# A change to a kernel

A Trainium2 kernel in raw Bass. Each change is traced through the code before it is run; then its result is given, and at the end why.

## The inputs

From the reference program:

~~~python
kernel_name = 'mk_decoder_postln_d1_seqx_r8_706f54'
~~~

The reference program's inputs, by name, type and shape:

~~~text
x: float32 [4, 512, 128]
ctx_1024: float32 [4, 77, 128]
L0_attn_W_in: float32 [642, 128]
L0_attn_conv_w: float32 [384, 1, 4]
L0_attn_conv_b: float32 [384]
L0_attn_A_log: float32 [2]
L0_attn_dt_bias: float32 [2]
L0_attn_D_skip: float32 [2]
L0_attn_W_out: float32 [128, 256]
L0_xattn_Wq: float32 [128, 128]
L0_xattn_bq: float32 [128]
L0_xattn_Wk: float32 [128, 128]
L0_xattn_bk: float32 [128]
L0_xattn_Wv: float32 [128, 128]
L0_xattn_bv: float32 [128]
L0_xattn_Wo: float32 [128, 128]
L0_xattn_bo: float32 [128]
L0_ffn_router_w: float32 [8, 128]
L0_ffn_w1: float32 [8, 256, 128]
L0_ffn_v1: float32 [8, 256, 128]
L0_ffn_w2: float32 [8, 256, 128]
~~~

## The kernel

This version passes the check below. Parts that the changes do not touch are left out, as marked.

~~~python
from contextlib import ExitStack
import numpy as np
import concourse.bass as bass
from concourse import mybir
F32 = mybir.dt.float32
F32R = mybir.dt.float32r
U32 = mybir.dt.uint32
ALU = mybir.AluOpType
ACT = mybir.ActivationFunctionType
AX = mybir.AxisListType
P = 128
NB, L, D = 4, 512, 128
NT = L // P
NS = 64
NC = 3
TAPS = 4
NH = 2
HA, DH, G, J = 16, 8, 4, 4
S = 77
E, FC = 8, 2
U = E * FC
# ... lines 22 to 27 left out
IDENT, TRI, LAST, ONES, MQ, MK, KEEP, IND, SELC, IOTA = 0, 128, 256, 384, 512, 513, 514, 515, 531, 539
# ... lines 29 to 48 left out
def decoder_kernel(nc, x_feat, x_tok, ctx_feat, small, cst, bo_row, w_in, w_out, wq, wk, wv, wo,
                   router, w1, v1, w2, out):
    with ExitStack() as ctx:
        def sb(name, shape, dt=F32):
            return ctx.enter_context(nc.sbuf_tensor(name, shape, dt))
        def sem(name):
            return ctx.enter_context(nc.semaphore(name))
# ... lines 56 to 67 left out
        wr = sb("wr", [P, E])
        w1H = sb("w1H", [P, 2, E * FC * P], F32R)
        w1L = sb("w1L", [P, 2, E * FC * P], F32R)
        w2s = sb("w2s", [P, E * FC, D])
        ident = con[:, IDENT:IDENT + P]
# ... lines 73 to 76 left out
        sel = sb("sel", [P, HA + E], F32R)
# ... lines 78 to 80 left out
        sc = sb("sc", [P, NB, 4, NT * NH])
# ... lines 82 to 86 left out
        scb = sb("scb", [P, 4, NT * NH])
# ... lines 88 to 90 left out
        xs = sb("xs", [P, NC, L])
# ... lines 92 to 95 left out
        res = [sb(f"res{k}", [P, NT, D]) for k in range(3)]
# ... lines 97 to 107 left out
        pr = sb("pr", [P, 2, J, L])
        rsum = sb("rsum", [P, L])
        att = sb("att", [P, L])
        x2 = sb("x2", [P, NB, NT, D])
        x2H = sb("x2H", [P, L], F32R)
        x2L = sb("x2L", [P, L], F32R)
        lg = sb("lg", [P, 6, NT, E])
        lmx = sb("lmx", [P, 4, NT])
# ... lines 116 to 127 stand in the diff
        wkH, wkL, cxH, cxL = qst[:, 0, :], qst[:, 1, :], qst[:, 2, 0:NB * S], qst[:, 3, 0:NB * S]
        cx = res[0][:, :, :].rearrange("p t d -> p (t d)")[:, 0:NB * S]
# ... lines 130 to 143 stand in the diff
        M = [ctx.enter_context(nc.psum_tensor(f"moe{i}", [P, 512], F32)) for i in range(3)]
        Y = ctx.enter_context(nc.psum_tensor("moe_y", [P, 512], F32))
        ld_x, ld_tok, ld_late, ld_ctx, ld_w, ld_c, ld_moe = (sem(n) for n in (
            "ld_x", "ld_tok", "ld_late", "ld_ctx", "ld_w", "ld_c", "ld_moe"))
        c_low, stored = sem("c_low"), sem("stored")
        su = {n: sem(f"su_{n}") for n in (
            "high", "low", "taps", "dt_p", "dt_x", "dt_neg", "dt_exp", "log1p", "dt", "dta", "aexp",
            "cs_p", "cs", "end_p", "end_d", "end_exp", "end_w", "total", "key_p", "key32", "keyH",
# ... lines 152 to 166 stand in the diff
            if k <= 0:
                return
            v = counts[name] * b + k
            if not isinstance(v, int):
                if alone:
                    v = eng.to_reg(v)
                    eng.wait_ge(ld_c, 32)
                eng.wait_ge(done[name], v)
            elif v > 0:
                eng.wait_ge(done[name], v)
# ... lines 177 to 184 stand in the diff
            sp.dma_start(con[:, :], cst).then_inc(ld_c, 16)
            sp.dma_start(sm[:, :], small).then_inc(ld_c, 16)
            sp.dma_start(xf, x_feat).then_inc(ld_x, 16)
            sp.dma_start(cx, ctx_feat).then_inc(ld_ctx, 16)
            sp.dma_start(wqk[:, 1, :], wk).then_inc(ld_ctx, 16)
            sp.dma_start(wqk[:, 0, :], wq).then_inc(ld_ctx, 16)
            sp.dma_start(wvs[:, :], wv).then_inc(ld_ctx, 16)
            sp.dma_start(wout[:, :, :], w_out).then_inc(ld_late, 16)
            sp.dma_start(bo[:, :], bo_row).then_inc(ld_late, 16)
            sp.dma_start(wos[:, :], wo).then_inc(ld_late, 16)
            sp.dma_start(wr[:, :], router).then_inc(ld_late, 16)
            sp.dma_start(w1s[:, 0, :], w1).then_inc(ld_moe, 16)
            sp.dma_start(w1s[:, 1, :], v1).then_inc(ld_moe, 16)
            sp.dma_start(w2s[:, :, :], w2).then_inc(ld_moe, 16)
            def load_tokens(b):
                reach(sp, "res0", b - 1, 1)
                sp.dma_start(xt[:, :, :], x_tok[:, b, :, :]).then_inc(ld_tok, 16)
# ... lines 202 to 208 stand in the diff
                sp.dma_start(out[:, b, :, :], x2[:, b, :, :]).then_inc(stored, 16)
            load_tokens(0)
            lower_c(0)
            with sp.Fori(1, NB) as b:
# ... lines 213 to 216 left out
            sp.wait_ge(stored, 16 * NB)
        @block.tensor
        def _(pe):
# ... lines 220 to 223 left out
            def setup():
                pe.wait_ge(ld_x, 16)
                pe.wait_ge(ld_w, 16)
                for t in range(NB * NT):
                    mm = pe.matmul(F[0][:, NH * t:NH * t + NH], xf[:, t * P:(t + 1) * P],
                                   win[:, WDT:WDT + NH], start=True, stop=True)
                mm.then_inc(su["dt_p"], 1)
# ... lines 231 to 234 left out
                pe.matmul(F[2][:, 0:NB * NT * NH].rearrange("p (b c) -> p b c", b=NB), last,
                          sc[:, :, 0, :], start=True, stop=True).then_inc(su["end_p"], 1)
# ... lines 237 to 243 left out
                for b in range(NB):
                    mm = pe.matmul(M[0][0:S, b * D:(b + 1) * D], cx[:, b * S:(b + 1) * S], wvs[:, :],
                                   start=True, stop=True)
                mm.then_inc(su["val_p"], 1)
            def unit(m, u):
                e, f = divmod(u, FC)
# ... lines 250 to 282 stand in the diff
                        col = scb[:, 0, NH * c + h:NH * c + h + 1]
                        mm = pe.matmul(F[1 + h][:, c * P:(c + 1) * P], col.to_broadcast([P, P]), ident,
                                       start=True, stop=True)
# ... lines 286 to 297 stand in the diff
                    mm = pe.transpose(F[1][:, c * NS:(c + 1) * NS], xs[0:NS, 2, c * P:(c + 1) * P], ident[0:NS, 0:NS])
                mm.then_inc(done["btT"], 1)
# ... lines 300 to 302 left out
                for c in range(NT):
                    mm = pe.matmul(F[2][:, c * P:(c + 1) * P], xs[0:NS, 2, c * P:(c + 1) * P],
                                   clow[:, c * P:(c + 1) * P], start=True, stop=True)
                mm.then_inc(done["gdot"], 1)
# ... lines 307 to 309 left out
                for h in range(NH):
                    for c in range(NT - 1):
                        mm = pe.matmul(F[(1, 3)[h]][0:NS, c * P:(c + 1) * P], bw[:, h, c, :],
                                       xtok(h, c), start=True, stop=True)
                    mm.then_inc(done["upd"], 1)
                for h in range(NH):
                    reach(pe, "m_r", b, 4 * h + 4)
                    reach(pe, "csd_r", b, h + 1)
                    for c in range(NT):
                        o = F[(0, 2)[h]][:, c * P:(c + 1) * P]
                        mm = pe.matmul(o, xtok(h, c), dd[:, h, c * P:(c + 1) * P],
                                       start=True, stop=(c == 0))
                        if c:
                            reach(pe, "s_r", b, NH * c if c < NT - 1 else 6)
# ... lines 324 to 329 stand in the diff
                        mm = pe.matmul(F[1][:, t * D:(t + 1) * D], y1[:, h, t * P:(t + 1) * P],
                                       wout[:, h, :], start=(h == 0), stop=(h == NH - 1))
                mm.then_inc(done["wout_d"], 1)
                units(m, AT_NORM1)
                reach(pe, "norm0", b, 4)
                for t in range(NT):
                    mm = pe.transpose(F[3][:, t * P:(t + 1) * P], x1[:, t, :], ident)
                mm.then_inc(done["x1T"], 1)
                reach(pe, "x1h", b, 1)
                reach(pe, "x1l", b, 1)
# ... lines 340 to 348 stand in the diff
                        reach(pe, "tmax", b, i - 3)
# ... lines 350 to 356 stand in the diff
                                      smHL[:, t, :, :].rearrange("p k h -> p (k h)"), ident)
                mm.then_inc(done["mT"], 1)
                reach(pe, "mt_r", b, 1)
                def scores(p):
                    reach(pe, "prob", b, p)
                    for i in range(2):
                        h = 2 * p + i
                        pe.matmul(F[i][0:S, :], kst[:, h, :], qst[:, h // J, :], start=True, stop=False)
                        mm = pe.matmul(F[i][0:S, :], sel[:, h:h + 1].to_broadcast([P, S]), mt[:, :], start=False, stop=True)
                    mm.then_inc(done["ksc"], 1)
# ... lines 367 to 373 stand in the diff
                                           start=(g == 0), stop=(g == G - 1))
# ... lines 375 to 419 stand in the diff
            pe.wait_ge(su["moeH"], 2)
            pe.wait_ge(su["moeL"], 2)
# ... lines 422 to 427 stand in the diff
        @block.scalar
        def _(act):
            def setup():
                act.wait_ge(ld_w, 16)
                act.activation(winH[:, WZ:WX], win[:, WZ:WX], ACT.Copy, scale=0.5).then_inc(su["high"], 1)
                act.activation(winH[:, WX:WDT], win[:, WX:WDT], ACT.Copy).then_inc(su["high"], 1)
                act.wait_ge(ld_x, 16)
                act.activation(xfH[:, :], xf[:, :], ACT.Copy).then_inc(su["high"], 1)
                act.wait_ge(ld_c, 32)
                act.activation(aexp[:, :], sm[:, ALOG:ALOG + NH], ACT.Exp).then_inc(su["aexp"], 1)
                act.wait_ge(su["dt_neg"], 1)
                act.activation(dtx[:, 1, :], dtx[:, 1, :], ACT.Exp).then_inc(su["dt_exp"], 1)
                act.wait_ge(su["end_d"], 1)
                act.activation(sc[:, :, 2, :], sc[:, :, 2, :], ACT.Exp).then_inc(su["end_exp"], 1)
                act.wait_ge(su["end_p"], 1)
                act.activation(sc[:, :, 3, :], F[2][:, 0:NB * NT * NH].rearrange("p (b c) -> p b c", b=NB),
                               ACT.Exp).then_inc(su["total"], 1)
                act.wait_ge(ld_ctx, 64)
                act.activation(cxH, cx, ACT.Copy).then_inc(su["high"], 1)
                act.activation(wkH, wqk[:, 1, :], ACT.Copy).then_inc(su["high"], 1)
                act.activation(wqH[:, :], wqk[:, 0, :], ACT.Copy).then_inc(su["high"], 1)
# ... lines 449 to 454 left out
                act.wait_ge(su["taps"], 1)
            def setup_experts():
# ... lines 457 to 473 stand in the diff
                    reach(act, "conv", b - 1, 9)
                    act.activation(raw[:, i, TAPS - 1:], F[i][:, :], ACT.Copy).then_inc(done["raw_c"], 1)
                    reach(act, "xs_r", b - 1, 3)
                    act.activation(acc[:, i, :], F[i][:, :], ACT.Identity,
                                   bias=cwh[:, NC * TAPS + i:NC * TAPS + i + 1],
# ... lines 479 to 482 left out
                    act.activation(gz[:, h, :], F[(3, 0)[h]][:, :], ACT.Tanh).then_inc(done["tanh_z"], 1)
                for h in range(NH):
# ... lines 485 to 501 stand in the diff
                for g in range(G):
                    reach(act, "qdot", b, g + 1)
# ... lines 504 to 515 stand in the diff
                        reach(act, "pv", b, g - 1)
# ... lines 517 to 546 stand in the diff
        @block.vector
        def _(dve):
            def f32(ap):
                return ap.bitcast(F32)
            def over(ap, n):
                return ap.unsqueeze(1).broadcast_to([ap.shape[0], n, ap.shape[1]])
            def log1p():
                u, s, z, r = dtx[:, 1, :], dtx[:, 2, :], dtx[:, 3, :], dtx[:, 4, :]
                steps = [0]
                def then(i):
                    i.then_inc(su["log1p"], 1)
                    steps[0] += 1
                    dve.wait_ge(su["log1p"], steps[0])
# ... lines 560 to 569 left out
            def setup():
# ... lines 571 to 602 left out
                dve.tensor_tensor(sc[:, :, 2, :], F[2][:, 0:NB * NT * NH].rearrange("p (b c) -> p b c", b=NB),
                                  sc[:, :, 0, :], ALU.subtract).then_inc(su["end_d"], 1)
                dve.wait_ge(su["end_exp"], 1)
                dve.tensor_tensor(sc[:, :, 2, :], sc[:, :, 2, :], sc[:, :, 1, :], ALU.mult).then_inc(su["end_w"], 1)
                dve.wait_ge(su["high"], 6)
                dve.tensor_tensor(cxL, cx, f32(cxH), ALU.subtract).then_inc(su["low"], 1)
                dve.tensor_tensor(wkL, wqk[:, 1, :], f32(wkH), ALU.subtract).then_inc(su["low"], 1)
                dve.tensor_tensor(wqL[:, :], wqk[:, 0, :], f32(wqH[:, :]), ALU.subtract).then_inc(su["low"], 1)
                for g in range(G):
# ... lines 612 to 616 left out
                    dve.scalar_tensor_tensor(kst0, f32(kH), con[:, MK:MK + 1], k32,
                                             ALU.mult, ALU.add).then_inc(su["keyS"], 1)
                    dve.wait_ge(su["keyS"], g + 1)
                    dve.tensor_scalar(kc[:, :, g, :], kst0.rearrange("p (b s) -> p b s", b=NB),
                                      con[:, KEEP:KEEP + 1], None, ALU.mult).then_inc(su["key_in"], 1)
                dve.wait_ge(su["val_p"], 1)
                dve.tensor_copy(vc[:, :, :], M[0][0:S, :].rearrange("p (b d) -> p b d", b=NB)).then_inc(su["val_in"], 1)
            def unit(m, u):
                a, k = M[2 * u % 3], M[(2 * u + 1) % 3]
                reach(dve, "tanh_m", m, u + 1)
                dve.scalar_tensor_tensor(mt_u[:, u % 2, :], mt_u[:, u % 2, :], 1.0, a[:, :],
# ... lines 628 to 641 stand in the diff
                    reach(dve, f"stat{k}", b, t + 1, alone=True)
                    dve.bn_aggr(mv[:, k, t, :], bst[:, k, t, :]).then_inc(done[f"mv{k}"], 1)
            def normalise(k, b, out):
                reach(dve, f"mv{k}", b, NT)
                reach(dve, f"rstd{k}", b, 1)
                for t in range(NT):
# ... lines 648 to 662 stand in the diff
                            reach(dve, "conv", b, NC * (s - 1) + i + 1)
                        dve.scalar_tensor_tensor(acc[:, i, :], raw[:, i, k:k + L], cwh[:, TAPS * i + k:TAPS * i + k + 1],
                                                 acc[:, i, :], ALU.mult, ALU.add).then_inc(done["conv"], 1)
                for h in range(NH):
# ... lines 667 to 673 stand in the diff
                    for c in range(NT):
                        dve.tensor_scalar(dd[:, h, c * P:(c + 1) * P], F[1 + h][:, c * P:(c + 1) * P],
                                          scb[:, 0, NH * c + h:NH * c + h + 1], 0.0,
# ... lines 677 to 687 stand in the diff
                        dve.tensor_scalar(bw[:, h, c, :], F[1][:, c * NS:(c + 1) * NS],
                                          scb[:, 2, NH * c + h:NH * c + h + 1], None, ALU.mult).then_inc(done["bw_r"], 1)
                reach(dve, "gdot", b, 1)
                dve.tensor_tensor(gm[:, :].rearrange("p (c q) -> p c q", c=NT),
                                  F[2][:, :].rearrange("p (c q) -> p c q", c=NT), over(tri, NT),
                                  ALU.mult).then_inc(done["gm_r"], 1)
                units(m, AT_SCAN)
                reach(dve, "gm_r", b, 1)
                for h in range(NH):
                    reach(dve, "dec", b, h + 1)
                    for c in range(NT):
                        q = slice(c * P, (c + 1) * P)
                        dve.scalar_tensor_tensor(dd[:, h, q], dd[:, h, q], scb[:, 1, NH * c + h:NH * c + h + 1],
                                                 gm[:, q], ALU.mult, ALU.mult).then_inc(done["m_r"], 1)
                for c in range(NT - 1):
                    for h in range(NH):
# ... lines 704 to 707 left out
                        else:
                            reach(dve, "s_r", b, NH * (c - 1) + h + 1)
                            i = dve.scalar_tensor_tensor(st[:, h, c, :], st[:, h, c - 1, :],
                                                         scb[0:NS, 3, NH * c + h:NH * c + h + 1], new,
                                                         ALU.mult, ALU.add)
                        i.then_inc(done["s_r"], 1)
                for h in range(NH):
# ... lines 715 to 720 stand in the diff
                                  xt[:, :, :], ALU.add).then_inc(done["res0"], 1)
                statistics(0, b)
                units(m, AT_NORM1)
                normalise(0, b, x1)
                reach(dve, "x1h", b, 1)
                dve.tensor_tensor(x1L[:, :], F[3][:, :], f32(x1H[:, :]), ALU.subtract).then_inc(done["x1l"], 1)
                for g in range(G):
                    reach(dve, "q32_r", b, g + 1)
                    dve.tensor_copy(qst[:, g, :], q32[:, g % 2, :]).then_inc(done["qh_r"], 1)
# ... lines 730 to 737 stand in the diff
                reach(dve, "tmax", b, NT * G)
                dve.tensor_copy(smH[:, :, :], smax[:, :, :]).then_inc(done["msplit"], 1)
# ... lines 740 to 754 stand in the diff
                units(m, AT_NORM2)
                normalise(1, b, res[1])
                reach(dve, "x2h", b, 1)
# ... lines 758 to 776 stand in the diff
                then(dve.tensor_tensor(lg[:, 2, :, :], lg[:, 1, :, :], per_expert(lmx[:, 2, :]), ALU.mult), alone=True)
                for t in range(NT):
                    dve.max(top[:, t, :], lg[:, 2, t, :]).then_inc(done["topv"], 1)
                for t in range(NT):
                    reach(dve, "topv", b, t + 1, alone=True)
                    dve.max_index(topi[:, t, :], top[:, t, :], lg[:, 2, t, :]).then_inc(done["topv"], 1)
                reach(dve, "topv", b, 2 * NT)
                then(dve.tensor_copy(topf[:, :, :], topi[:, :, :]))
                then(dve.tensor_tensor(lmx[:, 1, :], top[:, :, 0], top[:, :, 1], ALU.add))
                then(dve.reciprocal(lmx[:, 3, :], lmx[:, 1, :]))
                iota = con[:, IOTA:IOTA + E]
                for t in range(NT):
                    dve.tensor_scalar(lg[:, 3, t, :], iota, topf[:, t, 0:1], None, ALU.is_equal).then_inc(done["topv"], 1)
                for t in range(NT):
                    reach(dve, "topv", b, 2 * NT + t + 1)
                    dve.scalar_tensor_tensor(lg[:, 3, t, :], iota, topf[:, t, 1:2], lg[:, 3, t, :],
                                             ALU.is_equal, ALU.add).then_inc(done["topv"], 1)
# ... lines 794 to 806 stand in the diff
        @block.gpsimd
        def _(pool):
            def setup():
                pool.memset(half[:, :], -0.5).then_inc(su["half"], 1)
                pool.memset(raw[:, :, 0:TAPS - 1], 0.0).then_inc(su["zero"], 1)
# ... lines 812 to 821 stand in the diff
                pool.wait_ge(su["moeH"], 1)
                pool.tensor_scalar(w1s[:, 0, :], w1s[:, 0, :], 0.5, None, ALU.mult).then_inc(su["half"], 1)
                pool.wait_ge(su["half"], 2)
# ... lines 825 to 835 stand in the diff
                        unit(m, u)
            def deviation(k, b):
                reach(pool, f"mv{k}", b, NT, alone=True)
                pool.tensor_scalar(rstd[:, k, 0, :], mv[:, k, :, 1], EPS, None, ALU.add).then_inc(done[f"eps{k}"], 1)
                reach(pool, f"eps{k}", b, 1)
# ... lines 841 to 856 stand in the diff
                units(m, AT_CONV)
                pool.wait_ge(c_low, 16 * (b + 1))
                for h in range(NH):
                    reach(pool, "ecs_r", b, h + 1)
                    pool.tensor_tensor(ecs[:, h, :], clow[:, :], ecs[:, h, :], ALU.mult).then_inc(done["csd_r"], 1)
                units(m, AT_SCAN)
# ... lines 863 to 881 stand in the diff
            pool.wait_ge(ld_late, 64)
            setup_experts()
            front(0, None)
            with pool.Fori(1, NB) as b:
# ... lines 886 to 892 stand in the diff
    a = {k: np.asarray(v) for k, v in inputs.items()}
    heads = np.arange(HA).reshape(G, J)
    stacked = (heads[:, :, None] * DH + (np.arange(32) % DH)[None, None, :]).reshape(-1)
    packed = (heads.T[:, :, None] * DH + np.arange(DH)[None, None, :]).reshape(-1)
    x = a["x"].reshape(NB * L, D)
# ... lines 898 to 933 left out
~~~

## The check

Each version is built for the chip and then run in the instruction-level simulator with its race detector on. The run must end, and the outputs must be finite and agree with the reference within bounds. A version can fail by a data race, a semaphore race, a deadlock, NaN or inf, wrong values, a read of memory that it has not written, or a refusal by the build. The simulator fills memory that was never written with NaN and refuses most reads of bytes that still belong to an earlier tile.

## Change 1, to the kernel above

~~~diff
--- before.py
+++ after.py
@@ -116,12 +116,8 @@
         top = sb("top", [P, NT, 8])
         topi = sb("topi", [P, NT, 8], U32)
         topf = sb("topf", [P, NT, 8])
-        cH = sb("cH", [P, NT, E], F32R)
-        cHL = sb("cHL", [P, NT, 2, E])
-        ct = sb("ct", [P, L], F32R)
-        cb = sb("cb", [P, E, L])
-        mt_u = sb("moe_u", [P, 2, L])
-        mt_h = sb("moe_h", [P, 2, L])
+        stage = sb("stage", [P, 8, L])
+        mt_u, mt_h, ye = stage[:, 0:2, :], stage[:, 2:5, :], stage[:, 5:7, :]
         xf = x2[:, :, :, :].rearrange("p b t d -> p (b t d)")
         win = gz[:, :, :].rearrange("p h l -> p (h l)")[:, 0:642]
         wqk = dd
@@ -130,14 +126,13 @@
         k32 = x1[:, :, :].rearrange("p t d -> p (t d)")[:, 0:NB * S]
         kst0 = res[1][:, :, :].rearrange("p t d -> p (t d)")[:, 0:NB * S]
         kH = x1H[:, 0:NB * S]
-        w1s = cb[:, :, :].rearrange("p e l -> p (e l)").rearrange("p (w k) -> p w k", w=2)
+        w1s = stage[:, :, :].rearrange("p e l -> p (e l)").rearrange("p (w k) -> p w k", w=2)
         y1 = acc
         ecs = pr[0:NS, 0, 0:NH, :]
         clow = pr[0:NS, 0, NH, :]
         gm = x2c = rsum
         q32 = dd
         x1bo = res[0]
-        yt = att
         def xtok(h, c):
             return raw[:, h, TAPS - 1 + c * P:TAPS - 1 + (c + 1) * P]
         F = [ctx.enter_context(nc.psum_tensor(f"front{i}", [P, 512], F32)) for i in range(4)]
@@ -152,15 +147,15 @@
             "keyS", "key_in", "val_p", "val_in", "zero", "sel", "moeH", "moeL", "half")}
         counts = dict(
             proj=5, csb=2, xtT=2, btT=1, gdot=1, upd=2, ydot=2, wout_d=1, x1T=1, qdot=4, tsc=16,
-            mT=1, ksc=8, pv=4, wo_d=1, x2T=1, logit=1, cT=1, cbd=8, ab=2 * U, w2d=U, yT=1,
+            mT=1, ksc=8, pv=4, wo_d=1, x2T=1, logit=1, ab=2 * U, w2d=U,
             raw_c=3, tap0=3, tanh_c=3, tanh_z=2, ecs_r=2, dec=2, xtok_r=2, x1h=1, q32_r=4, mt_r=1,
-            prob=8, attb_r=1, x2h=1, x2c_r=1, lexp=1, ct_r=1, cbs=8, tanh_m=U, yt_r=1,
+            prob=8, attb_r=1, x2h=1, x2c_r=1, lexp=1, tanh_m=U, ye_r=E,
             conv=9, xs_r=3, gz_r=2, dd_r=8, bw_r=6, gm_r=1, m_r=8, s_r=6, y1_r=2,
-            res0=1, res1=1, res2=1, stat0=4, stat1=4, stat2=4, mv0=4, mv1=4, mv2=4,
+            res0=1, res1=1, stat0=4, stat1=4, stat2=4, mv0=4, mv1=4, mv2=4,
             norm0=4, norm1=4, norm2=4, x1l=1, qh_r=4, qst_r=4, tmax=16, msplit=3,
-            att_r=1, rs_r=1, x2l=1, lgv=13, topv=16, moe_u=U, moe_h0=U,
-            copies=9, kept=1, csd_r=2, yg_r=2, bo_r=1, eps0=1, eps1=1, eps2=1, rstd0=1, rstd1=1, rstd2=1,
-            moe_h=U,
+            att_r=1, rs_r=1, x2l=1, lgv=10, topv=16, moe_u=U, moe_h=U,
+            scb_r=1, copies=8, csd_r=2, yg_r=2, bo_r=1, eps0=1, eps1=1, eps2=1, rstd0=1, rstd1=1, rstd2=1,
+            yadd=E,
         )
         done = {n: sem(n) for n in counts}
         def reach(eng, name, b, k, alone=False):
@@ -177,8 +172,10 @@
         def row(b):
             return bass.ds(b * L, L)
         block = ctx.enter_context(nc.Block())
-        AT_CONV, AT_SCAN, AT_NORM1, AT_MAX, AT_SCORE, AT_NORM2 = (
-            range(0, 3), range(3, 5), range(5, 7), range(7, 8), range(8, 14), range(14, 16))
+        LAST_TAP = (2, 0, 1)
+        AT_CONV, AT_SCAN, AT_GATE, AT_NORM1, AT_QUERY, AT_MAX, AT_SCORE, AT_SUM, AT_NORM2 = (
+            range(0, 4), range(4, 6), range(6, 7), range(7, 9), range(9, 10), range(10, 12),
+            range(12, 13), range(13, 15), range(15, 16))
         @block.sync
         def _(sp):
             sp.dma_start(win, w_in).then_inc(ld_w, 16)
@@ -202,7 +199,7 @@
             def lower_c(b):
                 reach(sp, "csd_r", b - 1, 2)
                 reach(sp, "gdot", b - 1, 1)
-                reach(sp, "xs_r", b, 3)
+                reach(sp, "xs_r", b, 1)
                 sp.dma_start(clow[:, :], xs[NS:P, 2, :]).then_inc(c_low, 16)
             def store(b):
                 reach(sp, "norm2", b, 4)
@@ -250,33 +247,45 @@
                 for which in range(2):
                     k = 2 * u + which
                     if k >= 3:
-                        reach(pe, "moe_u" if (k - 3) % 2 == 0 else "moe_h0", m, (k - 3) // 2 + 1)
+                        reach(pe, "moe_u" if (k - 3) % 2 == 0 else "moe_h", m, (k - 3) // 2 + 1)
                     w = slice(u * P, (u + 1) * P)
                     split3(M[k % 3][:, :], w1H[:, which, w], w1L[:, which, w], x2H[:, :], x2L[:, :], done["ab"])
-                if u > 0:
-                    down(m, u - 1)
+                if u >= 2:
+                    down(m, u - 2)
             def down(m, u):
+                if u == 0:
+                    reach(pe, "lgv", m, 2)
+                elif u % FC == 0:
+                    reach(pe, "ye_r", m, u // FC)
                 reach(pe, "moe_h", m, u + 1)
-                pe.matmul(Y[:, :], w2s[:, u, :], mt_h[:, u % 2, :], start=(u == 0),
-                          stop=(u == U - 1)).then_inc(done["w2d"], 1)
+                for t in range(NT):
+                    mm = pe.matmul(Y[:, t * D:(t + 1) * D], mt_h[:, u % 3, t * P:(t + 1) * P], w2s[:, u, :],
+                                   start=(u % FC == 0 and t == 0), stop=(u % FC == FC - 1 and t == NT - 1))
+                mm.then_inc(done["w2d"], 1)
+            def logits(b):
+                reach(pe, "x2c_r", b, 1)
+                for t in range(NT):
+                    mm = pe.matmul(Y[:, t * E:(t + 1) * E], x2c[:, t * P:(t + 1) * P], wr[:, :],
+                                   start=True, stop=True)
+                mm.then_inc(done["logit"], 1)
+                reach(pe, "x2h", b, 1)
+                reach(pe, "x2l", b, 1)
             def experts_end(m):
+                down(m, U - 2)
                 down(m, U - 1)
-                reach(pe, "yt_r", m, 1)
-                for t in range(NT):
-                    mm = pe.transpose(M[0][:, t * P:(t + 1) * P], yt[:, t * P:(t + 1) * P], ident)
-                mm.then_inc(done["yT"], 1)
             def units(m, which):
                 if m is not None:
                     for u in which:
                         unit(m, u)
             def front(b, m):
-                reach(pe, "cbs", b - 1, 8)
+                if m is not None:
+                    logits(m)
                 for i, col in enumerate((WX, WX + P, WX + 2 * P, WZ, WZ + P)):
                     if i == 4:
                         reach(pe, "tap0", b, 1)
                     split3(F[i % 4][:, :], winH[:, col:col + P], winL[:, col:col + P],
                            xfH[:, row(b)], xfL[:, row(b)], done["proj"])
-                reach(pe, "copies", b, 1)
+                reach(pe, "scb_r", b, 1)
                 for h in range(NH):
                     reach(pe, "tap0", b, 2 + h)
                     for c in range(NT):
@@ -286,12 +295,11 @@
                     mm.then_inc(done["csb"], 1)
                 units(m, AT_CONV)
                 for h in range(NH):
-                    reach(pe, "xs_r", b, h + 1)
+                    reach(pe, "xs_r", b, h + 2)
                     reach(pe, "gz_r", b, h + 1)
                     for c in range(NT):
                         mm = pe.transpose(F[(3, 0)[h]][:, c * P:(c + 1) * P], xs[:, h, c * P:(c + 1) * P], ident)
                     mm.then_inc(done["xtT"], 1)
-                reach(pe, "xs_r", b, 3)
                 reach(pe, "dd_r", b, 4, alone=True)
                 reach(pe, "ecs_r", b, 1, alone=True)
                 for c in range(NT - 1):
@@ -324,6 +332,7 @@
                             mm = pe.matmul(o, st[:, h, c - 1, :], ecs[:, h, c * P:(c + 1) * P],
                                            start=False, stop=True)
                     mm.then_inc(done["ydot"], 1)
+                units(m, AT_GATE)
                 reach(pe, "yg_r", b, 2)
                 for t in range(NT):
                     for h in range(NH):
@@ -340,9 +349,12 @@
                 for g in range(G):
                     split3(F[g][:, :], wqH[:, g * P:(g + 1) * P], wqL[:, g * P:(g + 1) * P],
                            x1H[:, :], x1L[:, :], done["qdot"])
-                reach(pe, "copies", b, 5)
+                units(m, AT_QUERY)
+                reach(pe, "copies", b, 4)
                 for i in range(NT * G):
                     t, g = divmod(i, G)
+                    if i == NT * G // 2:
+                        units(m, AT_MAX[0:1])
                     if t == 0:
                         reach(pe, "qst_r", b, g + 1)
                     else:
@@ -350,7 +362,7 @@
                     pe.matmul(F[g][:, 0:J * S], qst[:, g, t * P:(t + 1) * P],
                               kst[:, J * g:J * g + J, :].rearrange("p j s -> p (j s)"),
                               start=True, stop=True).then_inc(done["tsc"], 1)
-                units(m, AT_MAX)
+                units(m, AT_MAX[1:])
                 reach(pe, "msplit", b, 3)
                 for t in range(NT):
                     mm = pe.transpose(F[0][0:2 * HA, t * P:(t + 1) * P],
@@ -367,7 +379,7 @@
                 def values(g):
                     reach(pe, "prob", b, 2 * g + 2)
                     if g == 0:
-                        reach(pe, "copies", b, 9)
+                        reach(pe, "copies", b, 8)
                     for o, w in ((F[2], lambda h: vst[:, h, :]), (F[3], lambda h: ones[:, 32 * g:32 * g + 32])):
                         for j in range(J):
                             mm = pe.matmul(o[32 * j:32 * j + 32, :], w(J * g + j), pr[:, g % 2, j, :],
@@ -375,45 +387,29 @@
                     mm.then_inc(done["pv"], 1)
                 scores(0)
                 for p in range(1, 8):
-                    if p - 1 < len(AT_SCORE):
-                        units(m, AT_SCORE[p - 1:p])
+                    if p == 4:
+                        units(m, AT_SCORE)
                     scores(p)
                     if p % 2 == 0:
                         values(p // 2 - 1)
                 values(G - 1)
+                units(m, AT_SUM)
                 reach(pe, "attb_r", b, 1)
                 for t in range(NT):
                     mm = pe.matmul(F[0][:, t * D:(t + 1) * D], att[:, t * P:(t + 1) * P], wos[:, :],
                                    start=True, stop=True)
                 mm.then_inc(done["wo_d"], 1)
                 units(m, AT_NORM2)
+                if m is not None:
+                    experts_end(m)
                 reach(pe, "norm1", b, 4)
                 for t in range(NT):
                     mm = pe.transpose(F[1][:, t * P:(t + 1) * P], res[1][:, t, :], ident)
                 mm.then_inc(done["x2T"], 1)
-                if m is not None:
-                    experts_end(m)
-                reach(pe, "x2c_r", b, 1)
-                for t in range(NT):
-                    mm = pe.matmul(F[0][:, t * E:(t + 1) * E], x2c[:, t * P:(t + 1) * P], wr[:, :],
-                                   start=True, stop=True)
-                mm.then_inc(done["logit"], 1)
-                reach(pe, "lgv", b, 13)
-                for t in range(NT):
-                    mm = pe.transpose(F[2][0:2 * E, t * P:(t + 1) * P],
-                                      cHL[:, t, :, :].rearrange("p k e -> p (k e)"), ident)
-                mm.then_inc(done["cT"], 1)
-                reach(pe, "ct_r", b, 1)
-                reach(pe, "x2l", b, 1)
-                for e in range(E):
-                    if e >= 2:
-                        reach(pe, "cbs", b, e - 1)
-                    pe.matmul(F[(3, 1)[e % 2]][:, :], sel[:, HA + e:HA + e + 1].to_broadcast([P, P]), ct[:, :], start=True,
-                              stop=True).then_inc(done["cbd"], 1)
             setup()
             pe.wait_ge(su["key32"], G)
             pe.wait_ge(ld_late, 64)
-            pe.wait_ge(su["zero"], 6)
+            pe.wait_ge(su["zero"], 5)
             pe.wait_ge(su["sel"], 1)
             front(0, None)
             pe.wait_ge(su["val_in"], 1)
@@ -422,6 +418,7 @@
             pe.wait_ge(ld_moe, 48)
             with pe.Fori(1, NB) as b:
                 front(b, b - 1)
+            logits(NB - 1)
             for u in range(U):
                 unit(NB - 1, u)
             experts_end(NB - 1)
@@ -457,17 +454,30 @@
                 act.wait_ge(ld_moe, 48)
                 act.activation(w1H[:, 0, :], w1s[:, 0, :], ACT.Copy, scale=0.5).then_inc(su["moeH"], 1)
                 act.activation(w1H[:, 1, :], w1s[:, 1, :], ACT.Copy).then_inc(su["moeH"], 1)
+            def expert_out(m, e):
+                reach(act, "w2d", m, FC * e + FC)
+                reach(act, "yadd", m, e - 1)
+                if e == 0:
+                    reach(act, "lgv", m, 10)
+                for t in range(NT):
+                    i = act.mul(ye[:, e % 2, t * D:(t + 1) * D], Y[:, t * D:(t + 1) * D], lg[:, 5, t, e:e + 1])
+                i.then_inc(done["ye_r"], 1)
             def unit(m, u):
+                if u >= 4 and u % 2 == 0:
+                    expert_out(m, u // 2 - 2)
                 reach(act, "ab", m, 2 * u + 1)
-                reach(act, "moe_u", m, u - 1)
+                reach(act, "moe_h", m, u - 1)
                 act.activation(mt_u[:, u % 2, :], M[2 * u % 3][:, :], ACT.Tanh).then_inc(done["tanh_m"], 1)
             def units(m, which):
                 if m is not None:
                     for u in which:
                         unit(m, u)
             def experts_end(m):
-                reach(act, "w2d", m, U)
-                act.copy(yt[:, :], Y[:, :]).then_inc(done["yt_r"], 1)
+                expert_out(m, E - 2)
+                expert_out(m, E - 1)
+            def router(m):
+                reach(act, "lgv", m, 2)
+                act.activation(lg[:, 1, :, :], lg[:, 0, :, :], ACT.Exp).then_inc(done["lexp"], 1)
             def front(b, m):
                 for i in range(NC):
                     reach(act, "proj", b, i + 1)
@@ -485,17 +495,22 @@
                     reach(act, "csb", b, h + 1)
                     reach(act, "csd_r", b - 1, 2)
                     act.activation(ecs[:, h, :], F[1 + h][0:NS, :], ACT.Exp).then_inc(done["ecs_r"], 1)
-                for i in range(NC):
-                    reach(act, "conv", b, 7 + i)
+                units(m, AT_CONV[0:1])
+                if m is not None:
+                    router(m)
+                for k, i in enumerate(LAST_TAP):
+                    reach(act, "conv", b, 7 + k)
                     act.activation(xs[:, i, :], acc[:, i, :], ACT.Tanh).then_inc(done["tanh_c"], 1)
+                units(m, AT_CONV[1:2])
                 for h in range(NH):
                     reach(act, "dd_r", b, 4 * h + 4)
                     act.activation(dd[:, h, :], dd[:, h, :], ACT.Exp).then_inc(done["dec"], 1)
-                units(m, AT_CONV)
+                units(m, AT_CONV[2:])
                 for h in range(NH):
                     reach(act, "xtT", b, h + 1)
                     act.copy(raw[:, h, TAPS - 1:], F[(3, 0)[h]][:, :]).then_inc(done["xtok_r"], 1)
                 units(m, AT_SCAN)
+                units(m, AT_GATE)
                 units(m, AT_NORM1)
                 reach(act, "x1T", b, 1)
                 act.activation(x1H[:, :], F[3][:, :], ACT.Copy).then_inc(done["x1h"], 1)
@@ -504,12 +519,13 @@
                     reach(act, "qst_r", b, g - 1)
                     act.activation(q32[:, g % 2, :], F[g][:, :], ACT.Identity,
                                    bias=sm[:, BQ + g:BQ + g + 1]).then_inc(done["q32_r"], 1)
+                units(m, AT_QUERY)
                 units(m, AT_MAX)
                 reach(act, "mT", b, 1)
                 act.activation(mt[0:2 * HA, :], F[0][0:2 * HA, :], ACT.Copy).then_inc(done["mt_r"], 1)
                 for p in range(8):
-                    if 0 <= p - 1 < len(AT_SCORE):
-                        units(m, AT_SCORE[p - 1:p])
+                    if p == 4:
+                        units(m, AT_SCORE)
                     reach(act, "ksc", b, p + 1)
                     g, j = divmod(2 * p, J)
                     if g >= 2:
@@ -517,30 +533,21 @@
                     for i in range(2):
                         a = act.activation(pr[0:S, g % 2, j + i, :], F[i][0:S, :], ACT.Exp, scale=SCALE)
                     a.then_inc(done["prob"], 1)
+                units(m, AT_SUM)
                 reach(act, "att_r", b, 1)
                 act.activation(att[:, :], att[:, :], ACT.Identity, bias=sm[:, BV:BV + 1]).then_inc(done["attb_r"], 1)
                 units(m, AT_NORM2)
+                if m is not None:
+                    experts_end(m)
                 reach(act, "x2T", b, 1)
                 act.copy(x2c[:, :], F[1][:, :]).then_inc(done["x2c_r"], 1)
                 act.activation(x2H[:, :], F[1][:, :], ACT.Copy).then_inc(done["x2h"], 1)
-                if m is not None:
-                    experts_end(m)
-                reach(act, "lgv", b, 2)
-                act.activation(lg[:, 1, :, :], lg[:, 0, :, :], ACT.Exp).then_inc(done["lexp"], 1)
-                reach(act, "cT", b, 1)
-                act.activation(ct[0:2 * E, :], F[2][0:2 * E, :], ACT.Copy).then_inc(done["ct_r"], 1)
-                for e in range(E):
-                    reach(act, "cbd", b, e + 1)
-                    if e == 0 and m is not None:
-                        reach(act, "moe_h", m, U)
-                    elif e == 0:
-                        act.wait_ge(su["moeL"], 2)
-                    act.copy(cb[:, e, :], F[(3, 1)[e % 2]][:, :]).then_inc(done["cbs"], 1)
             setup()
             setup_experts()
             front(0, None)
             with act.Fori(1, NB) as b:
                 front(b, b - 1)
+            router(NB - 1)
             for u in range(U):
                 unit(NB - 1, u)
             experts_end(NB - 1)
@@ -628,14 +635,17 @@
                                          ALU.add, ALU.mult).then_inc(done["moe_u"], 1)
                 reach(dve, "moe_u", m, u + 1)
                 reach(dve, "ab", m, 2 * u + 2)
-                reach(dve, "moe_h", m, u - 1)
-                dve.tensor_tensor(mt_h[:, u % 2, :], mt_u[:, u % 2, :], k[:, :], ALU.mult).then_inc(done["moe_h0"], 1)
+                reach(dve, "w2d", m, u - 2)
+                dve.tensor_tensor(mt_h[:, u % 3, :], mt_u[:, u % 2, :], k[:, :], ALU.mult).then_inc(done["moe_h"], 1)
             def units(m, which):
                 if m is not None:
                     for u in which:
                         unit(m, u)
             def statistics(k, b):
-                reach(dve, f"res{k}", b, 1)
+                if k == 2:
+                    reach(dve, "yadd", b, E)
+                else:
+                    reach(dve, f"res{k}", b, 1)
                 for t in range(NT):
                     dve.bn_stats(bst[:, k, t, :], res[k][:, t, :]).then_inc(done[f"stat{k}"], 1)
                 for t in range(NT):
@@ -648,15 +658,15 @@
                     dve.tensor_scalar(out[:, t, :], res[k][:, t, :], mv[:, k, t, 0:1], rstd[:, k, 1, t:t + 1],
                                       ALU.subtract, ALU.mult).then_inc(done[f"norm{k}"], 1)
             def experts_end(m):
-                reach(dve, "yT", m, 1)
-                reach(dve, "kept", m, 1)
-                dve.tensor_tensor(res[2][:, :, :], M[0][:, :].rearrange("p (t d) -> p t d", t=NT),
-                                  x2[:, m, :, :], ALU.add).then_inc(done["res2"], 1)
                 statistics(2, m)
                 normalise(2, m, x2[:, m, :, :])
             def front(b, m):
+                if m is not None:
+                    router_logits(m)
                 for s, k in enumerate((2, 1, 0)):
-                    for i in range(NC):
+                    if s == 2:
+                        units(m, AT_CONV[0:1])
+                    for i in range(NC) if s < 2 else LAST_TAP:
                         if s == 0:
                             reach(dve, "tap0", b, i + 1)
                         else:
@@ -667,7 +677,8 @@
                     reach(dve, "tanh_z", b, h + 1)
                     dve.scalar_tensor_tensor(gz[:, h, :], gz[:, h, :], 1.0, F[(3, 0)[h]][:, :],
                                              ALU.add, ALU.mult).then_inc(done["gz_r"], 1)
-                reach(dve, "copies", b, 1)
+                units(m, AT_CONV[1:2])
+                reach(dve, "scb_r", b, 1)
                 for h in range(NH):
                     reach(dve, "csb", b, h + 1)
                     reach(dve, "ecs_r", b, h + 1)
@@ -677,11 +688,14 @@
                                           ALU.subtract, ALU.min).then_inc(done["dd_r"], 1)
                 if not isinstance(b, int):
                     dve.wait_ge(c_low, 16 * b)
-                for i in range(NC):
-                    reach(dve, "tanh_c", b, i + 1)
+                for k, i in enumerate(LAST_TAP):
+                    reach(dve, "tanh_c", b, k + 1)
                     dve.scalar_tensor_tensor(xs[:, i, :], xs[:, i, :], 1.0, acc[:, i, :],
                                              ALU.add, ALU.mult).then_inc(done["xs_r"], 1)
-                units(m, AT_CONV)
+                units(m, AT_CONV[2:3])
+                if m is not None:
+                    router(m)
+                units(m, AT_CONV[3:])
                 reach(dve, "btT", b, 1)
                 for h in range(NH):
                     for c in range(NT - 1):
@@ -715,6 +729,7 @@
                     reach(dve, "ydot", b, h + 1)
                     dve.scalar_tensor_tensor(y1[:, h, :], xs[:, h, :], sm[:, DSK + h:DSK + h + 1],
                                              F[(0, 2)[h]][:, :], ALU.mult, ALU.add).then_inc(done["y1_r"], 1)
+                units(m, AT_GATE)
                 reach(dve, "wout_d", b, 1)
                 dve.wait_ge(ld_tok, 16 * (b + 1))
                 dve.tensor_tensor(res[0][:, :, :], F[1][:, :].rearrange("p (t d) -> p t d", t=NT),
@@ -730,8 +745,11 @@
                     reach(dve, "qh_r", b, g + 1)
                     dve.scalar_tensor_tensor(qst[:, g, :], f32(qst[:, g, :]), con[:, MQ:MQ + 1], q32[:, g % 2, :],
                                              ALU.mult, ALU.add).then_inc(done["qst_r"], 1)
+                units(m, AT_QUERY)
                 for i in range(NT * G):
                     t, g = divmod(i, G)
+                    if i == 3 * NT * G // 4:
+                        units(m, AT_MAX[0:1])
                     reach(dve, "tsc", b, i + 1)
                     dve.tensor_reduce(smax[:, t, J * g:J * g + J], F[g][:, 0:J * S].rearrange("p (j s) -> p j s", j=J),
                                       AX.X, ALU.max).then_inc(done["tmax"], 1)
@@ -740,15 +758,17 @@
                 reach(dve, "msplit", b, 1)
                 dve.tensor_copy(smHL[:, :, 0, :], f32(smH[:, :, :])).then_inc(done["msplit"], 1)
                 dve.tensor_tensor(smHL[:, :, 1, :], smax[:, :, :], f32(smH[:, :, :]), ALU.subtract).then_inc(done["msplit"], 1)
-                units(m, AT_MAX)
+                units(m, AT_MAX[1:])
                 units(m, AT_SCORE)
                 reach(dve, "pv", b, G)
                 dve.reciprocal(rsum[:, :], F[3][:, :]).then_inc(done["rs_r"], 1)
+                units(m, AT_SUM)
                 reach(dve, "rs_r", b, 1)
                 dve.tensor_tensor(att[:, :], F[2][:, :], rsum[:, :], ALU.mult).then_inc(done["att_r"], 1)
                 reach(dve, "wo_d", b, 1)
                 reach(dve, "bo_r", b, 1)
-                reach(dve, "kept", b - 1, 1)
+                if m is not None:
+                    reach(dve, "yadd", m, 1)
                 dve.tensor_tensor(res[1][:, :, :], F[0][:, :].rearrange("p (t d) -> p t d", t=NT),
                                   x1bo[:, :, :], ALU.add).then_inc(done["res1"], 1)
                 statistics(1, b)
@@ -758,19 +778,20 @@
                 dve.tensor_tensor(x2L[:, :], F[1][:, :], f32(x2H[:, :]), ALU.subtract).then_inc(done["x2l"], 1)
                 if m is not None:
                     experts_end(m)
-                router(b)
+            def per_expert(ap):
+                return ap.unsqueeze(2).broadcast_to([P, NT, E])
+            def router_logits(b):
+                logits = Y[:, 0:NT * E].rearrange("p (t e) -> p t e", t=NT)
+                reach(dve, "logit", b, 1)
+                dve.tensor_reduce(lmx[:, 0, :], logits, AX.X, ALU.max).then_inc(done["lgv"], 1)
+                reach(dve, "lgv", b, 1)
+                dve.tensor_tensor(lg[:, 0, :, :], logits, per_expert(lmx[:, 0, :]), ALU.subtract).then_inc(done["lgv"], 1)
             def router(b):
-                def per_expert(ap):
-                    return ap.unsqueeze(2).broadcast_to([P, NT, E])
-                logits = F[0][:, 0:NT * E].rearrange("p (t e) -> p t e", t=NT)
-                step = [0]
+                step = [2]
                 def then(i, alone=False):
                     i.then_inc(done["lgv"], 1)
                     step[0] += 1
                     reach(dve, "lgv", b, step[0], alone)
-                reach(dve, "logit", b, 1)
-                then(dve.tensor_reduce(lmx[:, 0, :], logits, AX.X, ALU.max))
-                then(dve.tensor_tensor(lg[:, 0, :, :], logits, per_expert(lmx[:, 0, :]), ALU.subtract))
                 reach(dve, "lexp", b, 1)
                 then(dve.tensor_reduce(lmx[:, 1, :], lg[:, 1, :, :], AX.X, ALU.add))
                 then(dve.reciprocal(lmx[:, 2, :], lmx[:, 1, :]))
@@ -794,13 +815,12 @@
                 reach(dve, "topv", b, 4 * NT)
                 then(dve.tensor_tensor(lg[:, 4, :, :], lg[:, 2, :, :], lg[:, 3, :, :], ALU.mult))
                 then(dve.tensor_tensor(lg[:, 5, :, :], lg[:, 4, :, :], per_expert(lmx[:, 3, :]), ALU.mult))
-                then(dve.tensor_copy(cH[:, :, :], lg[:, 5, :, :]))
-                then(dve.tensor_copy(cHL[:, :, 0, :], f32(cH[:, :, :])))
-                then(dve.tensor_tensor(cHL[:, :, 1, :], lg[:, 5, :, :], f32(cH[:, :, :]), ALU.subtract))
             setup()
             front(0, None)
             with dve.Fori(1, NB) as b:
                 front(b, b - 1)
+            router_logits(NB - 1)
+            router(NB - 1)
             for u in range(U):
                 unit(NB - 1, u)
             experts_end(NB - 1)
@@ -812,10 +832,9 @@
                 pool.memset(kst[:, :, :].bitcast(F32), 0.0).then_inc(su["zero"], 1)
                 pool.memset(vst[:, :, :], 0.0).then_inc(su["zero"], 1)
                 pool.memset(mt[:, :].bitcast(F32), 0.0).then_inc(su["zero"], 1)
-                pool.memset(ct[:, :].bitcast(F32), 0.0).then_inc(su["zero"], 1)
+                pool.wait_ge(su["zero"], 4)
+                pool.memset(pr[64:P, :, :, :], 0.0).then_inc(su["zero"], 1)
                 pool.wait_ge(su["zero"], 5)
-                pool.memset(pr[64:P, :, :, :], 0.0).then_inc(su["zero"], 1)
-                pool.wait_ge(su["zero"], 6)
                 pool.wait_ge(ld_c, 32)
                 pool.tensor_copy(sel[:, :], con[:, IND:IND + HA + E]).then_inc(su["sel"], 1)
             def setup_experts():
@@ -825,11 +844,18 @@
                 pool.tensor_tensor(w1L[:, 0, :], w1s[:, 0, :], w1H[:, 0, :].bitcast(F32), ALU.subtract).then_inc(su["moeL"], 1)
                 pool.wait_ge(su["moeH"], 2)
                 pool.tensor_tensor(w1L[:, 1, :], w1s[:, 1, :], w1H[:, 1, :].bitcast(F32), ALU.subtract).then_inc(su["moeL"], 1)
+            def expert_add(m, e):
+                reach(pool, "yadd", m, e)
+                reach(pool, "ye_r", m, e + 1)
+                pool.tensor_tensor(res[2][:, :, :], ye[:, e % 2, :].rearrange("p (t d) -> p t d", t=NT),
+                                   res[1 if e == 0 else 2][:, :, :], ALU.add).then_inc(done["yadd"], 1)
             def unit(m, u):
-                reach(pool, "moe_h0", m, u + 1)
-                reach(pool, "cbs", m, u // FC + 1)
-                reach(pool, "w2d", m, u - 1)
-                pool.tensor_tensor(mt_h[:, u % 2, :], mt_h[:, u % 2, :], cb[:, u // FC, :], ALU.mult).then_inc(done["moe_h"], 1)
+                if u >= 4 and u % 2 == 0:
+                    expert_add(m, u // 2 - 2)
+            def experts_end(m):
+                expert_add(m, E - 2)
+                expert_add(m, E - 1)
+                deviation(2, m)
             def units(m, which):
                 if m is not None:
                     for u in which:
@@ -841,16 +867,17 @@
                 pool.tensor_tensor(rstd[:, k, 1, :], rstd[:, k, 0, :], half[:, :], ALU.pow).then_inc(done[f"rstd{k}"], 1)
             def front(b, m):
                 reach(pool, "wo_d", b - 1, 1)
-                pool.tensor_copy(scb[:, :, :], sc[:, b, :, :]).then_inc(done["copies"], 1)
+                pool.tensor_copy(scb[:, :, :], sc[:, b, :, :]).then_inc(done["scb_r"], 1)
                 if isinstance(b, int):
                     pool.wait_ge(su["key_in"], G)
                     pool.wait_ge(su["val_in"], 1)
                     pool.wait_ge(su["zero"], 3)
+                reach(pool, "scb_r", b, 1)
                 for j in range(J):
-                    reach(pool, "copies", b, j + 1)
+                    reach(pool, "copies", b, j)
                     rows = slice(32 * j, 32 * j + 32)
                     pool.tensor_copy(kst[rows, j:HA:J, :], kc[rows, b, :, :]).then_inc(done["copies"], 1)
-                reach(pool, "copies", b, J + 1)
+                reach(pool, "copies", b, J)
                 for g in range(G):
                     pool.tensor_copy(vst[0:S, J * g:J * g + J, DH * g:DH * g + DH],
                                      vc[:, b, 32 * g:32 * g + 32].rearrange("p (j d) -> p j d", j=J)).then_inc(done["copies"], 1)
@@ -863,19 +890,20 @@
                 for h in range(NH):
                     reach(pool, "y1_r", b, h + 1)
                     pool.tensor_tensor(y1[:, h, :], y1[:, h, :], gz[:, h, :], ALU.mult).then_inc(done["yg_r"], 1)
+                units(m, AT_GATE)
                 deviation(0, b)
                 units(m, AT_NORM1)
                 reach(pool, "norm0", b, NT)
                 pool.tensor_tensor(x1bo[:, :, :], x1[:, :, :], bo[:, :].unsqueeze(1).broadcast_to([P, NT, D]),
                                    ALU.add).then_inc(done["bo_r"], 1)
+                units(m, AT_QUERY)
                 units(m, AT_MAX)
                 units(m, AT_SCORE)
+                units(m, AT_SUM)
                 deviation(1, b)
                 units(m, AT_NORM2)
-                reach(pool, "norm1", b, NT)
-                pool.tensor_copy(x2[:, b, :, :], res[1][:, :, :]).then_inc(done["kept"], 1)
-                if m is not None:
-                    deviation(2, m)
+                if m is not None:
+                    experts_end(m)
             setup()
             pool.wait_ge(su["end_w"], 1)
             pool.wait_ge(su["total"], 1)
@@ -886,7 +914,7 @@
                 front(b, b - 1)
             for u in range(U):
                 unit(NB - 1, u)
-            deviation(2, NB - 1)
+            experts_end(NB - 1)
 def kernel(**inputs):
     import concourse.bacc as bacc
     from concourse.bass_utils import run_bass_kernel_spmd
~~~

### Trace

1. The hunks in order.
- Buffers: cH, cHL, ct, cb, moe_u and moe_h go. `stage` [P,8,L] arrives, with mt_u on rows 0-1, mt_h on 2-4 and ye on 5-6; w1s covers all eight rows. yt goes.
- counts: cT, cbd, cbs, yT, yt_r, ct_r, res2, kept and moe_h0 go. ye_r=8, yadd=8 and scb_r=1 come; copies becomes 8, lgv becomes 10.
- AT_* ranges are recut; LAST_TAP=(2,0,1) is new.
- SP: lower_c waits xs_r 1.
- PE: down lags by two units and writes token-major into Y; logits go to Y at the start of the next front; the combine broadcast goes.
- ACT: expert_out scales Y into ye; router, tanh_c and units are reordered.
- DVE: the router is split, the last taps reordered, and mt_h gets three slots.
- Pool: one memset fewer; expert_add replaces the multiply by cb.

2. Space and aliasing. Removed per partition: 128+256+2048+16384+4096+4096 bytes; added: 16384. Usage falls. w1s is 2*2048 = 4096 elements = 8*512, so the view fits. The danger is that mt_u, mt_h and ye overwrite raw w1 too early. The first mt_u write waits `reach(act, "ab", m, 1)`, and PE issues the first ab after `pe.wait_ge(su["moeH"], 2)` and `pe.wait_ge(su["moeL"], 2)`, which are the last readers. mt_h and ye come later still.

3. Setup counts. Memsets on zero are raw, kst, vst, mt = 4, then pr = 5. Pool waits 4 then 5; PE waits 5. Setup lines of other engines that are left out cannot be judged.

4. scb_r and copies. The scb copy gives 1; kst gives 4 and vst 4, so copies=8. Pool waits copies j before copy j, then J. PE waits 4 for kst and 8 for vst. PE and DVE wait scb_r before scb. All match.

5. LAST_TAP. Taps s=0,1 give conv 1..6 in order 0,1,2. At s=2 the order is 2,0,1, with waits 3+i+1 = 6,4,5, each covering that channel's second tap. conv 7,8,9 then mean channels 2,0,1. ACT waits 7+k with the same order, and xs_r 1,2,3 mean 2,0,1. SP reads xs[NS:P,2] after xs_r 1: right. PE transposes xs[:,h] after h+2: 2 for channel 0, 3 for channel 1. btT uses channel 2 after that. Does clow land on live pr? The b-1 pv reads finished before att, res1 and everything leading to this batch.

6. Router counts. router_logits gives 1, 2. router starts at 2: sum 3, reciprocal 4, product 5, topf 6, top sum 7, reciprocal 8, lg4 9, lg5 10. That equals counts lgv=10 and ACT's `reach(act, "lgv", m, 10)`. ACT's exp waits 2; DVE waits lexp. Previously 13, with three cH steps now gone.

7. Bank Y. logits(m) writes Y after x2c_r(m). Could ACT still be reading Y of m-1? On ACT, experts_end(m-1) precedes the x2c copy, and the Trainium skill's PSUM page says the ScalarE queue is strict FIFO. DVE reads the logits, and down(m,0) waits lgv 2, given by the second reader. down(2e+2) waits ye_r e+1, after ACT's four reads. expert_out(e) waits w2d 2e+2. So no two engines meet in the bank.

8. Written-bits in Y. Only u even, t=0 has start=True. The PSUM page says first_mm clears bits over the whole 2 KiB bank on the quadrants written; all four quadrants are written. Then t=1..3 find clear bits and overwrite; the odd u accumulates on all four slices. First expert: u=0 overwrites the logits, u=1 adds. Middle u=8,9 and last u=14,15 behave the same. Right, though delicate.

9. Shapes. lhsT mt_h [128 f, 128 tokens], rhs w2s[:,u,:] [128 f, D] give [tokens, D]. lg[:,5,t,e:e+1] is token-per-partition, [P,1]; ScalarE takes such a scale. Pool reads ye and res only, all SBUF, so the ban on PSUM holds.

10. mt_h slots. DVE write of u waits w2d u-2, so u=3 waits 1, meaning down(0) has read slot 0; u=15 waits 13, down(12). For u=0..2 of the next batch, DVE has already waited yadd E for the previous one in statistics(2), which follows w2d 16. mt_u: write u waits moe_h u-1, so unit u-2 has been read. M banks: k-3 even waits moe_u, odd waits moe_h, as the readers require; k<3 follows down(15), which waited moe_h 16.

11. ye slots. expert_out(e) waits yadd e-1: e=2 waits 1, e=7 waits 6, freeing the slot's last add. e=0,1 have no yadd wait, but e=0 waits lgv(m) 10, which DVE gives after it waited yadd(m-1) 8. lg[:,5] is rewritten behind that same wait.

12. res. Add 0 reads res[1] of m: norm1 precedes x2T, x2h, ab, w2d, ye_r. The next res[1] write waits `reach(dve, "yadd", m, 1)`. Add 0 writes res[2]; could normalise(2, m-1) still read it? It precedes router_logits(m) on DVE, and add 0 waits ye_r(m) 1, downstream of lgv(m) 10. Each later add waits the preceding yadd. x2 is now written only by normalise(2), and store waits norm2 4.

13. x2c is rsum and gm. PE reads it in logits(m); DVE's gm write waits gdot(b), later on PE. F banks: logits waits x2h and x2l, the last F[1] readers, before proj(b); x2c is earlier on ACT. The removed cbs wait guarded F[3]/F[1] for cb copies that no longer exist.

14. Deadlock in the conv section. ACT: ecs, unit 0, router, tanh_c, unit 1, dec, units 2-3. DVE: two tap rounds, unit 0, last taps, gz, unit 1, dd_r, xs, unit 2, router, unit 3. DVE unit 0 needs ACT unit 0, which needs csb, tap0 and lgv(m) only. ACT tanh_c needs conv 9, before DVE unit 1. dec needs dd_r, after unit 1 on both. xs needs tanh_c. PE's unit 3 wants moe_u 3 from DVE unit 2, which needs nothing PE holds back.

15. Deadlock later. ACT u=8 waits yadd 1: Pool at u=4, in AT_SCAN. u=10 waits 2: Pool u=6, after y1_r, which DVE gives before AT_GATE. u=12 waits 3: Pool u=8. u=14 waits 4: Pool u=10. PE puts unit 10 at i=8 of the score loop and DVE at i=12; PE's unit 10 needs only moe up to unit 9, and tsc 9-12 follow it. Unit 12 sits at p=4 on PE and ACT; DVE takes it before waiting pv. In experts_end, down(14) waits ye_r 7, which needs w2d 14 and yadd 5, both behind. expert 7 needs w2d 16 and yadd 6 (Pool u=14... before deviation 1). All precede x2T on PE and ACT, while DVE waits yadd 8 only after x2L.

16. Tail. PE logits(3), DVE router_logits and router, and ACT router precede the units; Pool's experts_end does the last adds and deviation(2). No cycle.

17. Weighing. No fault was found. The riskiest access is the reuse of bank Y for logits, then eight experts; it is closed by the lgv 2 and ye_r waits in down, with the bank-wide clear at t=0. What remains is doubt over unseen lines. The forecast is a pass.

Verdict before the run: it passes the check (chance of passing: 88 in 100).

### Result

The version passed the check.

## Why change 1 passed

A near version failed with a data race:

~~~text
RaceCondition: Single-core race (core 0)
READ(xs) without proper synchronization with prior op WRITE(xs) which is DVE instruction #67, but this READ is only synchronized with DVE instructions through #65. The current op is SDMA packets on HWDGE queue of SP (qSPDynamicHW) engines 0,1,2,3,4,5,6,7,8,9,10,11,12,13,14,15 (#16 on engine 0).
[cut]
~~~

From that version to this one (the hunks that bear on the fault; 4 others are left out):

~~~diff
--- before.py
+++ after.py
@@ -173,4 +173,5 @@
             return bass.ds(b * L, L)
         block = ctx.enter_context(nc.Block())
+        LAST_TAP = (2, 0, 1)
         AT_CONV, AT_SCAN, AT_GATE, AT_NORM1, AT_QUERY, AT_MAX, AT_SCORE, AT_SUM, AT_NORM2 = (
             range(0, 4), range(4, 6), range(6, 7), range(7, 9), range(9, 10), range(10, 12),
@@ -498,6 +499,6 @@
                 if m is not None:
                     router(m)
-                for i in range(NC):
-                    reach(act, "conv", b, 7 + i)
+                for k, i in enumerate(LAST_TAP):
+                    reach(act, "conv", b, 7 + k)
                     act.activation(xs[:, i, :], acc[:, i, :], ACT.Tanh).then_inc(done["tanh_c"], 1)
                 units(m, AT_CONV[1:2])
@@ -666,5 +667,5 @@
                     if s == 2:
                         units(m, AT_CONV[0:1])
-                    for i in range(NC):
+                    for i in range(NC) if s < 2 else LAST_TAP:
                         if s == 0:
                             reach(dve, "tap0", b, i + 1)
@@ -688,6 +689,6 @@
                 if not isinstance(b, int):
                     dve.wait_ge(c_low, 16 * b)
-                for i in range(NC):
-                    reach(dve, "tanh_c", b, i + 1)
+                for k, i in enumerate(LAST_TAP):
+                    reach(dve, "tanh_c", b, k + 1)
                     dve.scalar_tensor_tensor(xs[:, i, :], xs[:, i, :], 1.0, acc[:, i, :],
                                              ALU.add, ALU.mult).then_inc(done["xs_r"], 1)
~~~

The easiest place to break is the early copy of channel 2. The change lowers SP's wait to `reach(sp, "xs_r", b, 1)`, and `sp.dma_start(clow[:, :], xs[NS:P, 2, :])` follows it.

One increment suffices only if the first finished `xs` write is channel 2. `LAST_TAP = (2, 0, 1)` makes it so. DVE's last taps run in that order, so `conv` 7 is channel 2. ACT's loop pairs `conv` 7 with `i = 2`, and DVE's final `xs` loop pairs `tanh_c` 1 and `xs_r` 1 with it.

The near version has the same SP wait but `for i in range(NC)` in all three loops. There `xs_r` 1 means channel 0, and channel 2 comes with `xs_r` 3. The message fits: the SP DMA reads `xs` synchronized through DVE #65, while the prior write is #67. Likely these are the first and third of the three closing `xs` writes, two apart.

The kernel before the change was protected by `reach(sp, "xs_r", b, 3)`.

The deciding rule comes from the code: a count does not cover a write that the engine issues after the increment counted. The message confirms the missing order. A chip run of the near version was not run. Nothing printed orders that DMA after the channel 2 write, so clow could be stale there.

The trace in hindsight. The forecast was right. Step 5 decided it: `conv` waits 6, 4, 5, then 7, 8, 9 for channels 2, 0, 1, and `xs_r` 1 covering clow's source. Step 17 ranked bank Y as riskier, while the near run failed at `xs`.

Step 14 is false in "which needs csb, tap0 and lgv(m) only": ACT's unit 0 waits `ab` 1, and `lgv` 2 is waited by `router(m)` after it. Step 15 is false in "PE's unit 10 needs only moe up to unit 9": `down(m, 8)` also waits `ye_r` 4. ACT gives that at its unit 10 after `w2d` 8 and `yadd` 2, so no cycle arises. Step 12's "x2 is now written only by normalise(2)" is too wide: `xf` is a view of x2, and `sp.dma_start(xf, x_feat)` writes it in setup; it holds for the batch loop only.

The pass settles, for the simulator, the doubt over unseen lines and the shared use of Y. It settles nothing for the chip.

To carry over. When a consumer's wait on a shared counter is lowered, check in every producing loop of the chain which item the earlier count now stands for, and that the item read is that one.
